# A change to a kernel

A Trainium2 kernel in raw Bass. Each change is traced through the code before it is run; then its result is given, and at the end why.

## The inputs

The reference program's inputs, by name, type and shape:

~~~text
x: float32 [4, 128, 64, 64]
L0_conv_Wq: float32 [128, 128]
L0_conv_bq: float32 [128]
L0_conv_Wk: float32 [128, 128]
L0_conv_bk: float32 [128]
L0_conv_Wv: float32 [128, 128]
L0_conv_bv: float32 [128]
L0_conv_Wo: float32 [128, 128]
L0_conv_bo: float32 [128]
L0_conv_gamma: float32 [128]
L0_conv_beta: float32 [128]
L1_conv_conv_spatial_w: float32 [128, 128, 3, 3]
L1_conv_conv_spatial_b: float32 [128]
L1_conv_conv_spectral_w: float32 [256, 256, 1, 1]
L1_conv_conv_spectral_b: float32 [256]
L1_conv_in_proj_w: float32 [512, 128]
L1_conv_conv1d_w: float32 [256, 1, 4]
L1_conv_conv1d_b: float32 [256]
L1_conv_x_proj_w: float32 [40, 256]
L1_conv_dt_proj_w: float32 [256, 8]
L1_conv_dt_proj_b: float32 [256]
L1_conv_A_log: float32 [256, 16]
L1_conv_D: float32 [256]
L1_conv_out_proj_w: float32 [128, 256]
~~~

## The kernel

This version passes the check below. Parts that the changes do not touch are left out, as marked.

~~~python
import numpy as np
import concourse.bass as bass
import concourse.mybir as mybir
from contextlib import ExitStack
F32, F32R = mybir.dt.float32, mybir.dt.float32r
ACT = mybir.ActivationFunctionType
ALU = mybir.AluOpType
AX = mybir.AxisListType
B, C, H, W = 4, 128, 64, 64
L = H * W
HEADS = 4
D = C // HEADS
SCALE = D ** -0.5
CH = 512
NCH = L // CH
NT = L // 128
PAIRS = NT // 2
QUADS = NT // 4
LN_EPS = 1e-5
LN_EXP = "natural_log_exp_and_others"
PARTS = 3 * D
SHIFT = PARTS + 2
def clear(nc, sems):
    def part(e, n):
        for s in sems[n::4]:
            e.sem_clear(s)
    with nc.Block() as block:
        @block.vector
        def _(dve):
            part(dve, 0)
        @block.scalar
        def _(act):
            part(act, 1)
        @block.tensor
        def _(pe):
            part(pe, 2)
        @block.gpsimd
        def _(pool):
            part(pool, 3)
NS = B * HEADS * NCH
PRE = -NCH - 2
NF = B * NCH
def projection_at(n):
    if n < 0:
        return n - PRE if n - PRE < NCH else None
    at = n % (HEADS * NCH) - 1
    if n < NS - HEADS * NCH and at % 3 == 0 and at // 3 < NCH:
        return (n // (HEADS * NCH) + 1) * NCH + at // 3
    return None
def finish_at(n):
    n -= 1
    if 0 <= n < NS and n // NCH % HEADS == HEADS - 1:
        return n // (HEADS * NCH) * NCH + n % NCH
    return None
def last_slot(f):
    return f // NCH * HEADS * NCH + (HEADS - 1) * NCH + f % NCH
def max_tiles(n, v):
    if n < 0:
        if n >= -NCH and v in (0, 2):
            return [(v // 2, 4 * (n + NCH) + i) for i in range(4)]
        return []
    return [(n + 2, 4 * v + i) for i in range(4)] if n + 2 < NS else []
def exp_tiles(n, v):
    return [(n, 4 * v + i) for i in range(4)] if 0 <= n < NS else []
def ring_positions():
    d, a = {}, {}
    def add(ring, key):
        ring[key] = len(ring)
# ... lines 69 to 95 left out
def layer0(nc, x, w, z_ext, nb=B):
    qk_split = nc.dram_tensor("qk_split", [B, 2, 2, C, L], F32, kind="Internal").ap()
    v_dram = nc.dram_tensor("v_dram", [B, HEADS, 128, NT * D], F32, kind="Internal").ap()
    d_at, a_at = ring_positions()
    with ExitStack() as ctx:
        def sb(name, shape, dt=F32):
            return ctx.enter_context(nc.sbuf_tensor(name, shape, dt))
        names = []
        def sem(name):
            s = ctx.enter_context(nc.semaphore(name))
            names.append(s)
            return s
        ps = ctx.enter_context(nc.psum_tensor("ps", [128, 8, CH], F32))
# ... lines 109 to 145 left out
            def _(sp):
                for i, name in enumerate(("Wq", "Wk", "Wv", "Wo")):
                    sp.dma_start(w_sb[:, i, :], w[name]).then_inc(loaded, 16)
                for i, name in enumerate(("bq", "bk", "bo", "gamma", "beta")):
                    sp.dma_start(bias[:, i:i + 1], w[name].rearrange("(c o) -> c o", o=1)).then_inc(loaded, 16)
                sp.dma_start(bv_sb[:, :], w["bv"].rearrange("(o c) -> o c", o=1).to_broadcast([128, C])).then_inc(loaded, 16)
                sp.dma_start(id_sb[:, :], w["ident"]).then_inc(loaded, 16)
                sp.dma_start(sel_d[:, :], w["sel_den"]).then_inc(loaded, 16)
                sp.wait_ge(zero_ready, 1)
                for b in range(B):
                    for at in (0, W + L):
                        sp.dma_start(z_ext[b, :, at:at + W], z_sb[:, 0:W]).then_inc(loaded, 16)
                sp.wait_ge(loaded, 16 * (12 + 2 * B))
            @block.gpsimd
            def _(pool):
                pool.memset(z_sb[:, 0:W], 0.0).then_inc(zero_ready, 1)
                pool.memset(ones_d[:, :], 1.0)
                pool.memset(eps[:, :], LN_EPS)
                pool.memset(ones_c[:, :], 1.0 / C)
            @block.vector
            def _(dve):
                for buf in range(2):
                    nc.vector.memset(k_st[PARTS:128, buf, :].bitcast(F32), 1.0)
                dve.wait_ge(loaded, 16 * (12 + 2 * B))
                for r in range(0, 128, D):
                    nc.vector.tensor_copy(sel_o[r:r + D, :], id_sb[r:r + D, r:r + D])
            @block.scalar
            def _(act):
                nc.scalar.preload_act_table_set(LN_EXP)
# ... lines 175 to 186 left out
        MAX_BANK, EXP_BANK, OUT_BANK, DEN_BANK = 0, 3, 6, 7
        def batch_of(n):
            return n // (HEADS * NCH)
        def chunk(c):
            return slice(c * CH, c * CH + CH)
        def d_bank(key):
            return ps[:, MAX_BANK + d_at[key] % 3, :]
        def a_bank(key):
            return ps[:, EXP_BANK + a_at[key] % 3, :]
        def den_rows(f):
            return 32 * (f % 4), f % NCH // 4
        with nc.Block() as block:
            @block.sync
            def _(sp):
                def load_split(dst, b, h, i, cols, done):
                    for k, part in enumerate(((0, 1, 0), (0, 0, 1))[i]):
                        sp.dma_start(dst[D * k:D * k + D, :].bitcast(F32), qk_split[b, i, part, D * h:D * h + D, cols]).then_inc(done, 16)
                def stored(p):
                    sp.wait_ge(split_stored[p % 2], 64 * (p // 2 + 1))
                def load_x(p):
                    if p >= 2:
                        sp.wait_ge(d_ready, d_at["value", p - 2] + 1)
                    sp.dma_start(xc[:, p % 2, :], x[p // NCH, :, chunk(p % NCH)]).then_inc(x_in[p % 2], 16)
# ... lines 210 to 219 left out
                def load_q(m):
                    if m >= 4:
                        sp.wait_ge(a_ready, a_at["exp", m - 4, NT - 1] + 1)
                    stored(batch_of(m) * NCH + m % NCH)
                    load_split(q_ring[:, m % 4, :], batch_of(m), m // NCH % HEADS, 0, chunk(m % NCH), q_in[m % 4])
                def load_k(g):
                    if g >= 2:
                        sp.wait_ge(a_ready, a_at["exp", g * NCH - NCH - 1, NT - 1] + 1)
                    if g % HEADS == 0:
                        stored(g // HEADS * NCH + NCH - 2)
                        stored(g // HEADS * NCH + NCH - 1)
                    load_split(k_st[:, g % 2, :], g // HEADS, g % HEADS, 1, slice(0, L), k_in[g % 2])
                def load_v(g):
                    if g >= 2:
                        sp.wait_ge(av_done, (g - 1) * NCH * PAIRS)
                    if g % HEADS == 0:
                        sp.wait_ge(v_stored, 16 * (g // HEADS * NCH + NCH))
                    sp.dma_start(v_ring[:, g % 2, :, :].rearrange("p t d -> p (t d)"), v_dram[g // HEADS, g % HEADS, :, :]
                                 ).then_inc(v_in[g % 2], 16)
# ... lines 239 to 246 left out
                def store_max(m):
                    sp.wait_ge(d_done, d_at["turn", m] + 1)
                    for part in range(2):
                        sp.dma_start(q_ring[PARTS + part:PARTS + part + 1, m % 4, :].bitcast(F32), mrow[:, m % 2, part, :].bitcast(F32)
                                     ).then_inc(mrow_stored[m % 2], 16)
                def store_z(f):
                    sp.wait_ge(z_ready, f + 1)
                    sp.dma_start(z_ext[f // NCH, :, W + f % NCH * CH:W + f % NCH * CH + CH], z_sb[:, :]).then_inc(z_stored, 16)
# ... lines 255 to 287 left out
            def _(pe):
                def d_room(key):
                    if d_at[key] >= 3:
                        pe.wait_ge(d_done, d_at[key] - 2)
                def a_room(key):
                    if a_at[key] >= 3:
                        pe.wait_ge(a_done, a_at[key] - 2)
# ... lines 295 to 305 left out
                def exp_tile(n, t):
                    if t == 0:
                        pe.wait_ge(mrow_stored[n % 2], 32 * (n // 2 + 1))
                    a_room(("exp", n, t))
                    nc.tensor.matmul(a_bank(("exp", n, t)), k_st[0:SHIFT, n // NCH % 2, 128 * t:128 * t + 128],
                                     q_ring[0:SHIFT, n % 4, :], start=True, stop=True).then_inc(a_ready, 1)
# ... lines 312 to 332 left out
                def turn_max(m):
                    pe.wait_ge(mneg_ready, m + 1)
                    d_room(("turn", m))
                    nc.tensor.transpose(d_bank(("turn", m))[0:4, 0:128], mneg[:, m % 2, :], id_sb[:, :]).then_inc(d_ready, 1)
                def project(p, i):
                    if i == 0:
                        pe.wait_ge(x_in[p % 2], 16 * (p // 2 + 1))
                    a_room(("proj", p, i))
                    nc.tensor.matmul(a_bank(("proj", p, i)), w_sb[:, i, :], xc[:, p % 2, :], start=True, stop=True).then_inc(a_ready, 1)
                def project_v(p):
                    d_room(("value", p))
                    for j in range(4):
                        ins = nc.tensor.matmul(d_bank(("value", p))[:, 128 * j:128 * j + 128], xc[:, p % 2, 128 * j:128 * j + 128],
                                               w_sb[:, 2, :], start=True, stop=True)
                    ins.then_inc(d_ready, 1)
                def spread_den(f):
                    row, half = den_rows(f)
                    pe.wait_ge(den_stored[f % 2], 16 * (last_slot(f) // 2 + 1))
                    a_room(("den", f))
                    nc.tensor.matmul(a_bank(("den", f)), sel_d[row:row + 16, :], denom[row:row + 16, half, :],
                                     start=True, stop=True).then_inc(a_ready, 1)
                def join_heads(f):
                    pe.wait_ge(out_read, last_slot(f) + 1)
                    d_room(("join", f))
                    for h in range(HEADS):
                        ins = nc.tensor.matmul(d_bank(("join", f))[D * h:D * h + D, :], sel_o[:, :],
                                               heads_out[:, h, chunk(f % NCH)], start=True, stop=True)
                    ins.then_inc(d_ready, 1)
                def out_proj(f):
                    pe.wait_ge(d_done, d_at["join", f] + 1)
                    d_room(("wo", f))
                    nc.tensor.matmul(d_bank(("wo", f)), w_sb[:, 3, :], normed[:, :], start=True, stop=True).then_inc(d_ready, 1)
                def mean(f):
                    pe.wait_ge(d_done, d_at["wo", f] + 1)
                    d_room(("mean", f))
                    nc.tensor.matmul(d_bank(("mean", f)), ones_c[:, :], y_sb[:, :], start=True, stop=True).then_inc(d_ready, 1)
                def variance(f):
                    pe.wait_ge(squared, f + 1)
                    a_room(("var", f))
                    nc.tensor.matmul(a_bank(("var", f)), ones_c[:, :], square[:, :], start=True, stop=True).then_inc(a_ready, 1)
                for n in range(PRE, NS + 2):
                    p, f, g = projection_at(n), finish_at(n), finish_at(n - 1)
# ... lines 375 to 404 left out
            def _(act):
                def ready(key):
                    act.wait_ge(a_ready, a_at[key] + 1)
# ... lines 408 to 415 left out
                def read_out(n):
                    act.wait_ge(av_done, n * PAIRS + PAIRS)
                    f = batch_of(n) * NCH + n % NCH
                    if n // NCH % HEADS == 0 and f >= NCH:
                        act.wait_ge(d_done, d_at["join", f - NCH] + 1)
                    nc.scalar.copy(heads_out[:, n // NCH % HEADS, chunk(n % NCH)], ps[:, OUT_BANK, :]).then_inc(out_read, 1)
                def add_bias(p, i):
                    ready(("proj", p, i))
                    if p:
                        act.wait_ge(split_ready, 2 * p + i - 1)
                    nc.scalar.activation(full[:, i, :], a_bank(("proj", p, i)), ACT.Identity, bias=bias[:, i:i + 1]).then_inc(a_done, 1)
# ... lines 427 to 433 left out
                def squares(f):
                    act.wait_ge(d_done, d_at["mean", f] + 1)
                    nc.scalar.activation(square[:, :], centred[:, :], ACT.Square).then_inc(squared, 1)
# ... lines 437 to 443 left out
                def affine(f):
                    act.wait_ge(scale_ready, f + 1)
                    if f:
                        act.wait_ge(z_stored, 16 * f)
                    nc.scalar.activation(z_sb[:, :], scaled[:, :], ACT.Identity, bias=bias[:, 4:5], scale=bias[:, 3:4]).then_inc(z_ready, 1)
# ... lines 449 to 465 left out
            @block.gpsimd
            def _(pool):
                for n in range(NS):
                    for u in range(PAIRS):
                        pool.wait_ge(a_done, a_at["exp", n, 2 * u + 1] + 1)
                        if n * PAIRS + u >= 8:
                            pool.wait_ge(sum_used, n * PAIRS + u - 7)
                        pool.tensor_tensor(sums[:, u % 8, :], exps[:, u % 4, 0:CH], exps[:, u % 4, CH:2 * CH], ALU.add).then_inc(summed, 1)
            @block.vector
            def _(dve):
                def ready(key):
                    dve.wait_ge(d_ready, d_at[key] + 1)
                def max_tile(m, t):
                    ready(("max", m, t))
                    nc.vector.tensor_reduce(mpart[:, m % 2, t % 4, t // 4:t // 4 + 1], d_bank(("max", m, t)), AX.X, ALU.max
                                            ).then_inc(d_done, 1)
                def join_max(m):
                    dve.wait_ge(d_done, d_at["max", m, NT - 1] + 1)
                    nc.vector.tensor_reduce(mneg[:, m % 2, :], mpart[:, m % 2, :, :], AX.X, ALU.max, negate=True).then_inc(mneg_ready, 1)
                def read_den(n):
                    dve.wait_ge(sum_used, n * PAIRS + PAIRS)
                    if n >= 2:
                        dve.wait_ge(den_stored[n % 2], 16 * (n // 2))
                    nc.vector.tensor_copy(den_parts[:, n % 2, :], ps[:, DEN_BANK, :]).then_inc(den_read, 1)
                def shift_rows(m):
                    ready(("turn", m))
                    if m >= 2:
                        dve.wait_ge(mrow_stored[m % 2], 32 * (m // 2))
                    nc.vector.tensor_copy(mrow[:, m % 2, 0, :], d_bank(("turn", m))[0:4, 0:128]).then_inc(mrow_hi, 1)
                    dve.wait_ge(mrow_hi, m + 1)
                    nc.vector.tensor_tensor(mrow[:, m % 2, 1, :], d_bank(("turn", m))[0:4, 0:128], mrow[:, m % 2, 0, :].bitcast(F32),
                                            ALU.subtract).then_inc(d_done, 1)
                def high(p, i):
                    dve.wait_ge(a_done, a_at["proj", p, i] + 1)
                    if p >= 2:
                        dve.wait_ge(split_stored[p % 2], 64 * (p // 2))
                    nc.vector.tensor_copy(hilo[:, p % 2, i, 0, :], full[:, i, :]).then_inc(made, 1)
                def low(p, i):
                    dve.wait_ge(made, 2 * p + i + 1)
                    nc.vector.tensor_tensor(hilo[:, p % 2, i, 1, :], full[:, i, :], hilo[:, p % 2, i, 0, :].bitcast(F32), ALU.subtract
                                            ).then_inc(split_ready, 1)
# ... lines 507 to 515 left out
                def normalise(f):
                    ready(("join", f))
                    dve.wait_ge(recip_ready, f + 1)
                    nc.vector.tensor_tensor(normed[:, :], d_bank(("join", f)), recip[:, :], ALU.mult).then_inc(d_done, 1)
                def add_x(f):
                    ready(("wo", f))
                    dve.wait_ge(f_in, 16 * f + 16)
                    nc.vector.scalar_tensor_tensor(y_sb[:, :], d_bank(("wo", f)), bias[:, 2:3], x_f[:, :], ALU.add, ALU.add
                                                   ).then_inc(d_done, 1)
                def centre(f):
                    ready(("mean", f))
                    if f:
                        dve.wait_ge(squared, f)
                    nc.vector.tensor_tensor(centred[:, :], y_sb[:, :], d_bank(("mean", f)), ALU.subtract).then_inc(d_done, 1)
                def scale(f):
                    dve.wait_ge(rstd_ready, f + 1)
                    if f:
                        dve.wait_ge(z_ready, f)
                    nc.vector.tensor_tensor(scaled[:, :], centred[:, :], rstd[:, :], ALU.mult).then_inc(scale_ready, 1)
                for n in range(PRE, NS + 2):
                    p, f, g = projection_at(n), finish_at(n), finish_at(n - 1)
# ... lines 537 to 563 left out
def denominators():
    m = np.zeros((4, 32, HEADS, D), np.float32)
    for h in range(HEADS):
        m[:, 4 * h:4 * h + 4, h] = 1
    return m.reshape(128, 128)
ST = 16
GC = 128 // ST
INNER = 2 * C
LC = 512
STEPS = L // LC
ROWS = LC // W
HALO = (ROWS + 2) * W
GROUPS = INNER // GC
RANK = 8
def layer1(nc, z_ext, w, out, nb=B):
    NIT = nb * STEPS
    dt_dram = nc.dram_tensor("dt_dram", [2, INNER, LC], F32, kind="Internal").ap()
    with ExitStack() as ctx:
        def sb(name, shape, dt=F32):
            return ctx.enter_context(nc.sbuf_tensor(name, shape, dt))
        names = []
        def sem(name):
            s = ctx.enter_context(nc.semaphore(name))
            names.append(s)
            return s
        ps = ctx.enter_context(nc.psum_tensor("ps1", [128, 8, CH], F32))
        U_BANK, Y_BANK, O_BANK, ITEM_BANK = 0, 4, 5, 6
        NU = 4
# ... lines 592 to 603 left out
        wout = sb("wout", [128, 2, C])
        cols = sb("cols", [128, 9])
# ... lines 606 to 608 left out
        hil0 = sb("hil0", [128, W])
# ... lines 610 to 612 left out
        xs = sb("xs", [128, 2, 2, LC])
        gz = sb("gz", [128, 2, 2, LC])
        s_u = sb("s_u", [128, 2, 4, LC], F32R)
# ... lines 616 to 619 left out
        stage_j = sb("stage_j", [128, ROWS, W])
        edt = sb("edt", [128, 2, LC])
        dt = sb("dt", [128, 2, LC])
        ux = sb("ux", [128, 2, LC])
        hi_u = sb("hi_u", [128, 2, LC], F32R)
        lo_u = sb("lo_u", [128, 2, LC], F32R)
        xd = sb("xd", [128, LC])
        yt = sb("yt", [128, 2, LC])
        NDA, NHH, NHC = 16, 8, 8
        d_a = sb("d_a", [128, NDA, LC])
        hh = sb("hh", [128, NHH, LC])
        hc = sb("hc", [128, NHC, LC])
        loaded, mixed, a_exp, carry_zero, row_zero, halved = [sem(n) for n in (
            "loaded1", "mixed", "a_exp", "carry_zero", "row_zero", "halved")]
        NLOAD = 15 * 16
        with nc.Block() as block:
            @block.sync
            def _(sp):
                for dst, src in (
                        (win[:, :], w["win"]), (xs[:, :, :, :].rearrange("p a b c -> p (a b c)")[:, 0:4 * INNER],
                                                w["taps"].rearrange("(o k) e -> o (k e)", o=1).to_broadcast([C, 4 * INNER])),
                        (wxd[:, :, :], w["wxd"]), (wdt[:, :], w["wdt"]), (sel_b[:, :], w["sel_b"]), (sel_c[:, :], w["sel_c"]),
                        (hh[:, 0:2, :].rearrange("p a b -> p (a b)"), w["sel_g"]), (sel_y[:, :, :], w["sel_y"]),
                        (wconv[:, :, :], w["wconv"]), (wspec[:, :, :], w["wspec"]), (hilb[:, :], w["hilb"]),
                        (hil0[:, :], w["hil0"].to_broadcast([128, W])), (wout[:, :, :], w["wout"]), (cols[:, :], w["cols"]),
                        (a_neg[:, :], w["a_log"])):
                    sp.dma_start(dst, src).then_inc(loaded, 16)
                sp.wait_ge(loaded, NLOAD)
            @block.gpsimd
            def _(pool):
                pool.memset(zp[:, :, :, :], 0.0)
                pool.memset(carry[:, :, :], 0.0)
                pool.memset(row0[:, :, :], 0.0).then_inc(row_zero, 1)
            @block.scalar
            def _(act):
                act.wait_ge(loaded, NLOAD)
                nc.scalar.activation(a_neg[:, :], a_neg[:, :], ACT.Exp).then_inc(a_exp, 1)
                act.wait_ge(a_exp, 1)
                nc.scalar.mul(a_neg[:, :], a_neg[:, :], -1.0)
            @block.vector
            def _(dve):
                dve.wait_ge(loaded, NLOAD)
                nc.vector.tensor_copy(sel_g[:, :, :].rearrange("p a b -> p (a b)"), hh[:, 0:2, :].rearrange("p a b -> p (a b)"))
                nc.vector.tensor_tensor(wtap[:, :, :],
                                        xs[:, :, :, :].rearrange("p a b c -> p (a b c)")[:, 0:4 * INNER].rearrange("p (k e) -> p k e", k=4),
                                        win[:, 0:INNER].rearrange("p (o e) -> p o e", o=1).to_broadcast([C, 4, INNER]), ALU.mult)
                RR, RI, IR, II = range(4)
                nc.vector.tensor_tensor(wmix[:, 0, :], wspec[:, RR, :], wspec[:, II, :], ALU.add)
                nc.vector.tensor_tensor(wmix[:, 1, :], wspec[:, RR, :], wspec[:, II, :], ALU.subtract)
                nc.vector.tensor_tensor(wmix[:, 2, :], wspec[:, IR, :], wspec[:, RI, :], ALU.subtract)
                nc.vector.tensor_tensor(wmix[:, 3, :], wspec[:, IR, :], wspec[:, RI, :], ALU.add).then_inc(mixed, 1)
                dve.wait_ge(mixed, 1)
                nc.vector.tensor_scalar_mul(wmix[:, :, :], wmix[:, :, :], 0.5).then_inc(halved, 1)
                dve.wait_ge(row_zero, 1)
                nc.vector.tensor_scalar(row0[:, 0, :], hil0[:, :], cols[:, 8:9], None, ALU.mult).then_inc(halved, 1)
                dve.wait_ge(halved, 2)
                nc.vector.tensor_tensor(wconv[:, 4, :], wconv[:, 4, :], wmix[:, 0, :], ALU.add)
                nc.vector.tensor_tensor(row0[:, 0, 0:1], row0[:, 0, 0:1], cols[:, 7:8], ALU.add)
# ... lines 678 to 685 left out
        XS, XD, DT, BI, CI, GATE, GI, NITEM = 0, 2, 3, 5, 6, 7, 9, 10
        G = GROUPS
        def ge(e, s, value):
            if value > 0:
                e.wait_ge(s, value)
        def column(g):
            half, jj, i = g // 16, g // 4 % 4, g % 4
            return 2 * half + i // 2, jj + 4 * (i % 2)
        def channels(g):
            half, jj, i = g // 16, g // 4 % 4, g % 4
            return 128 * half + 32 * i + GC * jj
        def steps(prepare, emit, tail):
            for g in range(G):
                prepare(0, 0, g)
            for it in range(NIT):
                emit(it, it % 2)
            tail()
        with nc.Block() as block:
            @block.sync
            def _(sp):
                def load(j):
                    p, b, lc = j % 2, j % NIT // STEPS, j % STEPS
                    if j >= 2:
                        sp.wait_ge(item, (j - 2) * NITEM + GI + 1)
                    ge(sp, flipped, 2 * j)
                    sp.dma_start(za[:, p, :], z_ext[b, :, bass.ds(lc * LC, HALO)]).then_inc(z_in, 16)
                    last = (STEPS - 1 - lc) * LC + W
                    sp.dma_start(stage_j[:, 0:ROWS - 1, :], z_ext[b, :, bass.ds(last + W, LC - W)].rearrange("c (h w) -> c h w", w=W)).then_inc(z_in, 16)
                    sp.dma_start(stage_j[:, ROWS - 1, :], z_ext[b, :, bass.ds((STEPS - lc) % STEPS * LC + W, W)]).then_inc(z_in, 16)
                def load_padded(j):
                    p, b, lc = j % 2, j // STEPS, j % STEPS
                    ge(sp, z_used, j - 1)
                    sp.dma_start(zp[:, p, :, 1:W + 1], z_ext[b, :, bass.ds(lc * LC, HALO)].rearrange("c (h w) -> c h w", w=W)).then_inc(zp_in, 16)
                def store(j, p):
                    b, lc = j // STEPS, j % STEPS
                    sp.wait_ge(o_full, j + 1)
                    sp.dma_start(out[b, :, bass.ds(lc * LC, LC)], o_sb[:, p, :]).then_inc((o_even, o_odd)[p], 16)
                def store_dt(j, p):
                    sp.wait_ge(dt_sum, j + 1)
                    sp.dma_start(dt_dram[p].rearrange("(h q) l -> q h l", h=2), dt[:, :, :]).then_inc(dt_stored, 16)
                def place_u(j, p):
                    ge(sp, u_rep, (j - 1) * G)
                    sp.wait_ge(hi_ready, j + 1)
                    for part in range(2):
                        a = slice(64 * part, 64 * part + 64)
                        sp.dma_start(s_u[a, p, part::2, :].bitcast(F32), hi_u[a, :, :].bitcast(F32)).then_inc(u_placed, 16)
                    sp.wait_ge(lo_ready, j + 1)
                    for part in range(2):
                        a, b = slice(64 * part, 64 * part + 64), slice(64 - 64 * part, 128 - 64 * part)
                        sp.dma_start(s_u[b, p, part::2, :].bitcast(F32), lo_u[a, :, :].bitcast(F32)).then_inc(u_placed, 16)
                def load_dt(j, p, g):
                    if g == 0:
                        sp.wait_ge(dt_stored, j * 16 + 16)
                    c = channels(g)
                    sp.dma_start(d_a[:, g % NDA, :], dt_dram[p, c:c + GC, :].rearrange("c (o l) -> c o l", o=1).to_broadcast([GC, ST, LC])
                                 ).then_inc(dt_in[g % NDA], 16)
                def emit(it, p):
                    for t in range(G):
                        if t == G - NDA:
                            store_dt(it + 1, 1 - p)
                        sp.wait_ge(scanned, it * G + t + 1)
                        if t + NDA < G:
                            load_dt(it, p, t + NDA)
                        else:
                            load_dt(it + 1, 1 - p, t + NDA - G)
                        if t == 18 and it:
                            store(it - 1, 1 - p)
                        if t == 27:
                            place_u(it + 1, 1 - p)
                        if t == 6 and it + 2 <= NIT:
                            load(it + 2)
                        if t == 8 and it + 1 < NIT:
                            load_padded(it + 1)
                load(0)
                load_padded(0)
                load(1)
                store_dt(0, 0)
                for g in range(NDA):
                    load_dt(0, 0, g)
                place_u(0, 0)
                for it in range(NIT):
                    emit(it, it % 2)
                store(NIT - 1, 1)
                sp.wait_ge(u_placed, 64 * (NIT + 1))
                sp.wait_ge(o_even, 16 * (NIT // 2))
                sp.wait_ge(o_odd, 16 * (NIT // 2))
                for i in range(NDA):
                    sp.wait_ge(dt_in[i], 16 * (NIT * G // NDA + 1))
                sp.wait_ge(z_in, 48 * (NIT + 1))
            @block.tensor
            def _(pe):
                def bank(n):
                    return ps[:, ITEM_BANK + n % 2, :]
                def begin(j, n):
                    ge(pe, item_read, j * NITEM + n - 1)
                def prepare(j, p, g):
                    if 1 <= g <= 7:
                        if g == 1:
                            pe.wait_ge(z_in, j * 48 + 48)
                        for n in (g - 1,) if g < 7 else (6, 7):
                            h, k = n // 4, n % 4
                            if k == 0:
                                begin(j, XS + h)
                            ins = nc.tensor.matmul(bank(XS + h), wtap[:, k, 128 * h:128 * h + 128],
                                                   za[:, p, W - 3 + k:W - 3 + k + LC], start=(k == 0), stop=(k == 3))
                            if k == 3:
                                ins.then_inc(item, 1)
                    elif g in (10, 11):
                        i = g - 10
                        if i == 0:
                            begin(j, XD)
                            pe.wait_ge(item_read, j * NITEM + XS + 2)
                        ins = nc.tensor.matmul(bank(XD), wxd[:, i, :], xs[:, p, i, :], start=(i == 0), stop=(i == 1))
                        if i == 1:
                            ins.then_inc(item, 1)
                    elif g in (14, 15):
                        n = DT + g - 14
                        begin(j, n)
                        pe.wait_ge(item_read, j * NITEM + XD + 1)
                        nc.tensor.matmul(bank(n), wdt[:, 128 * (g - 14):128 * (g - 14) + 128], xd[:, :], start=True, stop=True
                                         ).then_inc(item, 1)
                    elif g in (18, 19):
                        n = BI + g - 18
                        begin(j, n)
                        nc.tensor.matmul(bank(n), (sel_b, sel_c)[g - 18][:, :], xd[:, :], start=True, stop=True).then_inc(item, 1)
                    elif g in (22, 23):
                        n, h = GATE + g - 22, g - 22
                        begin(j, n)
                        nc.tensor.matmul(bank(n), win[:, INNER + 128 * h:INNER + 128 * h + 128], za[:, p, W:W + LC],
                                         start=True, stop=True).then_inc(item, 1)
                    elif g == 29:
                        begin(j, GI)
                        pe.wait_ge(flipped, j * 2 + 2)
                        for i in range(LC // 128):
                            o = bank(GI)[:, 128 * i:128 * i + 128]
                            nc.tensor.matmul(o, za[:, p, W + 128 * i:W + 128 * i + 128], wmix[:, 2, :], start=True, stop=False)
                            ins = nc.tensor.matmul(o, zj[:, p, 128 * i:128 * i + 128], wmix[:, 3, :], start=False, stop=True)
                        ins.then_inc(item, 1)
                def fill(it, p, n):
# ... lines 825 to 832 left out
                    else:
                        nc.tensor.matmul(o, wmix[:, 1, :], zj[:, p, :], start=False, stop=False).then_inc(z_used, 1)
                def fill_g(it, p):
                    for i in range(LC // 128):
                        nc.tensor.matmul(ps[:, O_BANK, 128 * i:128 * i + 128], g_t[:, p, 128 * i:128 * i + 128], hilb[:, :],
                                         start=False, stop=False)
                def sum_states(it, n):
                    pe.wait_ge(hc_ready, it * G + 4 * n + 4)
                    if n % 4 == 0:
                        ge(pe, y_added, it * 2 + n // 4)
                    for i in range(4):
                        ins = nc.tensor.matmul(ps[32 * i:32 * i + 32, Y_BANK, :], sel_y[:, n % 4, :], hc[:, (4 * n + i) % NHC, :],
                                               start=(n % 4 == 0), stop=(n % 4 == 3))
                    ins.then_inc(y_done, 1)
                def out_proj(it, i):
                    if i == 0:
                        pe.wait_ge(gated, it * 2 + 2)
                    ins = nc.tensor.matmul(ps[:, O_BANK, :], wout[:, i, :], yt[:, i, :], start=False, stop=(i == 1))
                    if i == 1:
                        ins.then_inc(o_ready, 1)
                def repeat_u(it, p, g):
                    s, j = column(g)
                    if g == 0:
                        pe.wait_ge(u_placed, it * 64 + 64)
                    ge(pe, scanned, it * G + g - NU + 1)
                    nc.tensor.matmul(ps[:, U_BANK + g % NU, :], sel_g[:, j, :], s_u[:, p, s, :], start=True, stop=True).then_inc(u_rep, 1)
                FILLS = (17, 20, 21, 21, 23, 25, 25, 26, 27, 27)
                def emit(it, p):
                    for g in range(G):
                        repeat_u(it, p, g)
                        prepare(it + 1, 1 - p, g)
                        if g in (0, 4) and it:
                            sum_states(it - 1, 6 + g // 4)
                        if g in (12, 13) and it:
                            out_proj(it - 1, g - 12)
                        for n in range(10):
                            if FILLS[n] == g:
                                fill(it, p, n)
                        if g == 30:
                            fill_g(it, p)
                        if g >= 8 and g % 4 == 0:
                            sum_states(it, g // 4 - 2)
                def tail():
                    sum_states(NIT - 1, 6)
                    sum_states(NIT - 1, 7)
                    for i in range(2):
                        out_proj(NIT - 1, i)
                steps(prepare, emit, tail)
            @block.scalar
            def _(act):
                def take(j, n):
                    act.wait_ge(item, j * NITEM + n + 1)
                    return ps[:, ITEM_BANK + n % 2, :]
                def silus(dst, j, n, bias):
                    for h in range(2):
                        nc.scalar.activation(dst[:, h, :], take(j, n + h), ACT.Silu, bias=bias(h)).then_inc(item_read, 1)
                    nc.scalar.preload_act_table_set(LN_EXP)
                def prepare(j, p, g):
                    if g == 3:
                        act.wait_ge(z_in, j * 48 + 48)
                        ge(act, z_used, j - 1)
                        zf = zj[:, p, :].rearrange("p (h w) -> p h w", w=W)
                        nc.scalar.copy(zf[:, :, 0:1], stage_j[:, ::-1, 0:1]).then_inc(flipped, 1)
                        nc.scalar.copy(zf[:, :, 1:W], stage_j[:, ::-1, W - 1:0:-1]).then_inc(flipped, 1)
                    elif g == 9:
                        ge(act, y_added, j * 2 - 2)
                        silus(xs[:, p, :, :], j, XS, lambda h: cols[:, h:h + 1])
                    elif g == 13:
                        nc.scalar.copy(xd[:, :], take(j, XD)).then_inc(item_read, 1)
                    elif g in (17, 18):
                        h = g - 17
                        if h == 0:
                            ge(act, u_prod, j)
                            ge(act, dt_stored, j * 16)
                        nc.scalar.activation(dt[:, h, :], take(j, DT + h), ACT.Relu, bias=cols[:, 2 + h:3 + h])
                        nc.scalar.activation(edt[:, h, :], take(j, DT + h), ACT.Abs, bias=cols[:, 2 + h:3 + h]).then_inc(item_read, 1)
                    elif g == 19:
                        act.wait_ge(item_read, j * NITEM + DT + 2)
                        nc.scalar.activation(edt[:, :, :], edt[:, :, :], ACT.Exp, scale=-1.0).then_inc(sp_log, 1)
                    elif g == 20:
                        act.wait_ge(sp_log, j * 2 + 1)
                        nc.scalar.activation(edt[:, :, :], edt[:, :, :], ACT.Ln, bias=1.0).then_inc(sp_log, 1)
                    elif g in (21, 22):
                        nc.scalar.copy((b_rep, c_rep)[g - 21][:, p, :], take(j, BI + g - 21)).then_inc(item_read, 1)
                    elif g == 23:
                        act.wait_ge(u_prod, j + 1)
                        ge(act, u_placed, j * 64)
                        nc.scalar.copy(hi_u[:, :, :], ux[:, :, :]).then_inc(hi_ready, 1)
                    elif g == 27:
                        ge(act, gated, j * 2 - 2)
                        silus(gz[:, p, :, :], j, GATE, lambda h: 0.0)
                    elif g == 31:
                        nc.scalar.copy(g_t[:, p, :], take(j, GI)).then_inc(item_read, 1)
                KEEP = 6
                def last_state(it, p, g):
                    act.wait_ge(scanned, it * G + g + 1)
                    s, j = column(g)
                    nc.scalar.copy(carry[:, it % STEPS + 1, s * 8 + j:s * 8 + j + 1],
                                   hh[:, g % NHH, LC - 1:LC]).then_inc(kept, 1)
                def decay(it, g):
                    s, j = column(g)
                    act.wait_ge(dt_in[g % NDA], it * (16 * G // NDA) + 16 * (g // NDA) + 16)
                    nc.scalar.activation(d_a[:, g % NDA, :], d_a[:, g % NDA, :], ACT.Exp,
                                         scale=a_neg[:, s * 8 + j:s * 8 + j + 1]).then_inc(da_ready, 1)
                def emit(it, p):
                    for g in range(G):
                        decay(it, g)
                        if g >= KEEP:
                            last_state(it, p, g - KEEP)
                        elif it:
                            last_state(it - 1, 1 - p, G + g - KEEP)
                        prepare(it + 1, 1 - p, g)
                        if g == 16 and it:
                            output(it - 1, 1 - p)
                def output(it, p):
                    act.wait_ge(o_ready, it + 1)
                    if it >= 2:
                        act.wait_ge((o_even, o_odd)[p], (it - p) * 8)
                    nc.scalar.activation(o_sb[:, p, :], ps[:, O_BANK, :], ACT.Identity, bias=cols[:, 6:7]).then_inc(o_copied, 1)
                def tail():
                    for g in range(G - KEEP, G):
                        last_state(NIT - 1, 1, g)
                    output(NIT - 1, 1)
                nc.scalar.preload_act_table_set(LN_EXP)
                steps(prepare, emit, tail)
            @block.vector
            def _(dve):
                def add_skip(it, p, half):
                    dve.wait_ge(y_done, it * 8 + 4 * half + 4)
                    ge(dve, o_ready, it)
                    nc.vector.scalar_tensor_tensor(yt[:, half, :], xs[:, p, half, :], cols[:, 4 + half:5 + half], ps[:, Y_BANK, :],
                                                   ALU.mult, ALU.add).then_inc(y_added, 1)
                def add_row(it, p):
                    dve.wait_ge(o_copied, it + 1)
                    nc.vector.tensor_tensor(o_sb[:, p, 0:W], o_sb[:, p, 0:W], row0[:, it % STEPS, :], ALU.add).then_inc(o_full, 1)
                def times_b(it, p, g):
                    dve.wait_ge(u_rep, it * G + g + 1)
                    if g == 0:
                        dve.wait_ge(item_read, it * NITEM + BI + 1)
                    bu = ps[:, U_BANK + g % NU, :]
                    nc.vector.tensor_tensor(bu, bu, b_rep[:, p, :], ALU.mult).then_inc(bu_ready, 1)
                def emit(it, p):
                    times_b(it, p, 0)
                    for g in range(G):
                        if g + 1 < G:
                            times_b(it, p, g + 1)
                        s, j = column(g)
                        dve.wait_ge(bu_ready, it * G + g + 1)
                        dve.wait_ge(da_ready, it * G + g + 1)
                        ge(dve, hc_ready, it * G + g - NHH + 1)
                        ge(dve, kept, it * G + g - NHH + 1)
                        nc.vector.tensor_tensor_scan(hh[:, g % NHH, :], d_a[:, g % NDA, :], ps[:, U_BANK + g % NU, :],
                                                     carry[:, it % STEPS, s * 8 + j:s * 8 + j + 1], ALU.mult, ALU.add).then_inc(scanned, 1)
                        if g == 21:
                            add_skip(it, p, 0)
                        if it:
                            if g == 5:
                                add_skip(it - 1, 1 - p, 1)
                            if g == 16:
                                add_row(it - 1, 1 - p)
                def tail():
                    add_skip(NIT - 1, 1, 1)
                    add_row(NIT - 1, 1)
                steps(lambda j, p, g: None, emit, tail)
            @block.gpsimd
            def _(pool):
                def gate(it, p, half):
                    pool.wait_ge(y_added, it * 2 + half + 1)
                    pool.tensor_tensor(yt[:, half, :], yt[:, half, :], gz[:, p, half, :], ALU.mult).then_inc(gated, 1)
                def prepare(j, p, g):
                    if g == 18:
                        pool.wait_ge(sp_log, j * 2 + 2)
                        pool.tensor_tensor(dt[:, :, :], dt[:, :, :], edt[:, :, :], ALU.add).then_inc(dt_sum, 1)
                    elif g == 19:
                        pool.wait_ge(dt_sum, j + 1)
                        pool.tensor_tensor(ux[:, :, :], dt[:, :, :], xs[:, p, :, :], ALU.mult).then_inc(u_prod, 1)
                    elif g == 23:
                        pool.wait_ge(hi_ready, j + 1)
                        ge(pool, u_placed, j * 64)
                        pool.tensor_tensor(lo_u[:, :, :], ux[:, :, :], hi_u[:, :, :].bitcast(F32), ALU.subtract).then_inc(lo_ready, 1)
                def emit(it, p):
                    for g in range(G):
                        pool.wait_ge(scanned, it * G + g + 1)
                        if g == 0:
                            pool.wait_ge(item_read, it * NITEM + CI + 1)
                        ge(pool, y_done, it * 8 + (g - NHC) // 4 + 1)
                        pool.tensor_tensor(hc[:, g % NHC, :], hh[:, g % NHH, :], c_rep[:, p, :], ALU.mult).then_inc(hc_ready, 1)
                        prepare(it + 1, 1 - p, g)
                        if g == 22:
                            gate(it, p, 0)
                        if g == 6 and it:
                            gate(it - 1, 1 - p, 1)
                def tail():
                    gate(NIT - 1, 1, 1)
                steps(prepare, emit, tail)
        clear(nc, names)
def hilbert():
    s = np.zeros(W)
    s[1:W // 2], s[W // 2 + 1:] = 1, -1
    return np.real(np.fft.ifft(1j * s[:, None] * np.fft.fft(np.eye(W), axis=0), axis=0))
def host(i):
# ... lines 1034 to 1063 left out
    w["hilb"] = np.kron(np.eye(2), hm.T).astype(f)
    w["hil0"] = c(hm[:, 0][None]).astype(f)
    w["wout"] = c(i["L1_conv_out_proj_w"].reshape(C, 2, 128).transpose(2, 1, 0))
    two = lambda v: v.reshape(2, 128).T
    w["cols"] = c(np.concatenate([two(i["L1_conv_conv1d_b"]), two(i["L1_conv_dt_proj_b"]), two(i["L1_conv_D"]),
                                  i["L1_conv_conv_spatial_b"][:, None], two(i["L1_conv_conv_spectral_b"])], 1))
    w["a_log"] = c(i["L1_conv_A_log"].reshape(GROUPS, 128).T)
    return w
def build(nc, x, l0, w, out):
    z_ext = nc.dram_tensor("z_ext", [B, C, L + 2 * W], F32, kind="Internal").ap()
    layer0(nc, x, l0, z_ext)
    layer1(nc, z_ext, w, out)
def kernel(**inputs):
# ... lines 1077 to 1087 left out
    aps = {n: nc.dram_tensor(n, v.shape, mybir.dt.from_np(v.dtype), kind="ExternalInput").ap() for n, v in arrays.items()}
    out = nc.dram_tensor("out", (B, C, L), F32, kind="ExternalOutput").ap()
# ... lines 1090 to 1093 left out
~~~

## The check

Each version is built for the chip and then run in the instruction-level simulator with its race detector on. The run must end, and the outputs must be finite and agree with the reference within bounds. A version can fail by a data race, a semaphore race, a deadlock, NaN or inf, wrong values, a read of memory that it has not written, or a refusal by the build. The simulator fills memory that was never written with NaN and refuses most reads of bytes that still belong to an earlier tile.

## Change 1, to the kernel above

~~~diff
--- before.py
+++ after.py
@@ -623,6 +623,7 @@
         ux = sb("ux", [128, 2, LC])
         hi_u = sb("hi_u", [128, 2, LC], F32R)
         lo_u = sb("lo_u", [128, 2, LC], F32R)
+        wskip = sb("wskip", [128, 2, 128])
         xd = sb("xd", [128, LC])
         yt = sb("yt", [128, 2, LC])
         NDA, NHH, NHC = 16, 8, 8
@@ -631,7 +632,7 @@
         hc = sb("hc", [128, NHC, LC])
         loaded, mixed, a_exp, carry_zero, row_zero, halved = [sem(n) for n in (
             "loaded1", "mixed", "a_exp", "carry_zero", "row_zero", "halved")]
-        NLOAD = 15 * 16
+        NLOAD = 16 * 16
         with nc.Block() as block:
             @block.sync
             def _(sp):
@@ -641,7 +642,7 @@
                         (wxd[:, :, :], w["wxd"]), (wdt[:, :], w["wdt"]), (sel_b[:, :], w["sel_b"]), (sel_c[:, :], w["sel_c"]),
                         (hh[:, 0:2, :].rearrange("p a b -> p (a b)"), w["sel_g"]), (sel_y[:, :, :], w["sel_y"]),
                         (wconv[:, :, :], w["wconv"]), (wspec[:, :, :], w["wspec"]), (hilb[:, :], w["hilb"]),
-                        (hil0[:, :], w["hil0"].to_broadcast([128, W])), (wout[:, :, :], w["wout"]), (cols[:, :], w["cols"]),
+                        (hil0[:, :], w["hil0"].to_broadcast([128, W])), (wout[:, :, :], w["wout"]), (cols[:, :], w["cols"]), (wskip[:, :, :], w["wskip"]),
                         (a_neg[:, :], w["a_log"])):
                     sp.dma_start(dst, src).then_inc(loaded, 16)
                 sp.wait_ge(loaded, NLOAD)
@@ -723,16 +724,6 @@
                 def store_dt(j, p):
                     sp.wait_ge(dt_sum, j + 1)
                     sp.dma_start(dt_dram[p].rearrange("(h q) l -> q h l", h=2), dt[:, :, :]).then_inc(dt_stored, 16)
-                def place_u(j, p):
-                    ge(sp, u_rep, (j - 1) * G)
-                    sp.wait_ge(hi_ready, j + 1)
-                    for part in range(2):
-                        a = slice(64 * part, 64 * part + 64)
-                        sp.dma_start(s_u[a, p, part::2, :].bitcast(F32), hi_u[a, :, :].bitcast(F32)).then_inc(u_placed, 16)
-                    sp.wait_ge(lo_ready, j + 1)
-                    for part in range(2):
-                        a, b = slice(64 * part, 64 * part + 64), slice(64 - 64 * part, 128 - 64 * part)
-                        sp.dma_start(s_u[b, p, part::2, :].bitcast(F32), lo_u[a, :, :].bitcast(F32)).then_inc(u_placed, 16)
                 def load_dt(j, p, g):
                     if g == 0:
                         sp.wait_ge(dt_stored, j * 16 + 16)
@@ -750,8 +741,6 @@
                             load_dt(it + 1, 1 - p, t + NDA - G)
                         if t == 18 and it:
                             store(it - 1, 1 - p)
-                        if t == 27:
-                            place_u(it + 1, 1 - p)
                         if t == 6 and it + 2 <= NIT:
                             load(it + 2)
                         if t == 8 and it + 1 < NIT:
@@ -762,11 +751,10 @@
                 store_dt(0, 0)
                 for g in range(NDA):
                     load_dt(0, 0, g)
-                place_u(0, 0)
                 for it in range(NIT):
                     emit(it, it % 2)
                 store(NIT - 1, 1)
-                sp.wait_ge(u_placed, 64 * (NIT + 1))
+                sp.wait_ge(u_placed, 32 * (NIT + 1))
                 sp.wait_ge(o_even, 16 * (NIT // 2))
                 sp.wait_ge(o_odd, 16 * (NIT // 2))
                 for i in range(NDA):
@@ -840,9 +828,10 @@
                     pe.wait_ge(hc_ready, it * G + 4 * n + 4)
                     if n % 4 == 0:
                         ge(pe, y_added, it * 2 + n // 4)
+                        nc.tensor.matmul(ps[:, Y_BANK, :], wskip[:, n // 4, :], xs[:, it % 2, n // 4, :], start=True, stop=False)
                     for i in range(4):
                         ins = nc.tensor.matmul(ps[32 * i:32 * i + 32, Y_BANK, :], sel_y[:, n % 4, :], hc[:, (4 * n + i) % NHC, :],
-                                               start=(n % 4 == 0), stop=(n % 4 == 3))
+                                               start=False, stop=(n % 4 == 3))
                     ins.then_inc(y_done, 1)
                 def out_proj(it, i):
                     if i == 0:
@@ -853,7 +842,8 @@
                 def repeat_u(it, p, g):
                     s, j = column(g)
                     if g == 0:
-                        pe.wait_ge(u_placed, it * 64 + 64)
+                        pe.wait_ge(hi_ready, it * 3 + 3)
+                        pe.wait_ge(u_placed, it * 32 + 32)
                     ge(pe, scanned, it * G + g - NU + 1)
                     nc.tensor.matmul(ps[:, U_BANK + g % NU, :], sel_g[:, j, :], s_u[:, p, s, :], start=True, stop=True).then_inc(u_rep, 1)
                 FILLS = (17, 20, 21, 21, 23, 25, 25, 26, 27, 27)
@@ -887,6 +877,18 @@
                     for h in range(2):
                         nc.scalar.activation(dst[:, h, :], take(j, n + h), ACT.Silu, bias=bias(h)).then_inc(item_read, 1)
                     nc.scalar.preload_act_table_set(LN_EXP)
+                def high(p, part):
+                    a = slice(64 * part, 64 * part + 64)
+                    nc.scalar.copy(s_u[a, p, part::2, :], ux[a, :, :]).then_inc(hi_ready, 1)
+                def place_low(j, p):
+                    act.wait_ge(lo_ready, j + 1)
+                    for part in range(2):
+                        a, b = slice(64 * part, 64 * part + 64), slice(64 - 64 * part, 128 - 64 * part)
+                        act.dma_start(s_u[b, p, part::2, :].bitcast(F32), lo_u[a, :, :].bitcast(F32)).then_inc(u_placed, 16)
+                def read_y(it, half):
+                    act.wait_ge(y_done, it * 8 + 4 * half + 4)
+                    ge(act, o_ready, it)
+                    nc.scalar.copy(yt[:, half, :], ps[:, Y_BANK, :]).then_inc(y_added, 1)
                 def prepare(j, p, g):
                     if g == 3:
                         act.wait_ge(z_in, j * 48 + 48)
@@ -916,8 +918,13 @@
                         nc.scalar.copy((b_rep, c_rep)[g - 21][:, p, :], take(j, BI + g - 21)).then_inc(item_read, 1)
                     elif g == 23:
                         act.wait_ge(u_prod, j + 1)
-                        ge(act, u_placed, j * 64)
+                        ge(act, lo_ready, j)
                         nc.scalar.copy(hi_u[:, :, :], ux[:, :, :]).then_inc(hi_ready, 1)
+                    elif g == 24:
+                        for part in range(2):
+                            high(p, part)
+                    elif g == 30:
+                        place_low(j, p)
                     elif g == 27:
                         ge(act, gated, j * 2 - 2)
                         silus(gz[:, p, :, :], j, GATE, lambda h: 0.0)
@@ -941,6 +948,10 @@
                             last_state(it, p, g - KEEP)
                         elif it:
                             last_state(it - 1, 1 - p, G + g - KEEP)
+                        if g == 23:
+                            read_y(it, 0)
+                        if g == 10 and it:
+                            read_y(it - 1, 1)
                         prepare(it + 1, 1 - p, g)
                         if g == 16 and it:
                             output(it - 1, 1 - p)
@@ -952,16 +963,12 @@
                 def tail():
                     for g in range(G - KEEP, G):
                         last_state(NIT - 1, 1, g)
+                    read_y(NIT - 1, 1)
                     output(NIT - 1, 1)
                 nc.scalar.preload_act_table_set(LN_EXP)
                 steps(prepare, emit, tail)
             @block.vector
             def _(dve):
-                def add_skip(it, p, half):
-                    dve.wait_ge(y_done, it * 8 + 4 * half + 4)
-                    ge(dve, o_ready, it)
-                    nc.vector.scalar_tensor_tensor(yt[:, half, :], xs[:, p, half, :], cols[:, 4 + half:5 + half], ps[:, Y_BANK, :],
-                                                   ALU.mult, ALU.add).then_inc(y_added, 1)
                 def add_row(it, p):
                     dve.wait_ge(o_copied, it + 1)
                     nc.vector.tensor_tensor(o_sb[:, p, 0:W], o_sb[:, p, 0:W], row0[:, it % STEPS, :], ALU.add).then_inc(o_full, 1)
@@ -983,15 +990,9 @@
                         ge(dve, kept, it * G + g - NHH + 1)
                         nc.vector.tensor_tensor_scan(hh[:, g % NHH, :], d_a[:, g % NDA, :], ps[:, U_BANK + g % NU, :],
                                                      carry[:, it % STEPS, s * 8 + j:s * 8 + j + 1], ALU.mult, ALU.add).then_inc(scanned, 1)
-                        if g == 21:
-                            add_skip(it, p, 0)
-                        if it:
-                            if g == 5:
-                                add_skip(it - 1, 1 - p, 1)
-                            if g == 16:
-                                add_row(it - 1, 1 - p)
+                        if g == 16 and it:
+                            add_row(it - 1, 1 - p)
                 def tail():
-                    add_skip(NIT - 1, 1, 1)
                     add_row(NIT - 1, 1)
                 steps(lambda j, p, g: None, emit, tail)
             @block.gpsimd
@@ -1007,8 +1008,8 @@
                         pool.wait_ge(dt_sum, j + 1)
                         pool.tensor_tensor(ux[:, :, :], dt[:, :, :], xs[:, p, :, :], ALU.mult).then_inc(u_prod, 1)
                     elif g == 23:
-                        pool.wait_ge(hi_ready, j + 1)
-                        ge(pool, u_placed, j * 64)
+                        pool.wait_ge(hi_ready, j * 3 + 1)
+                        ge(pool, u_placed, j * 32)
                         pool.tensor_tensor(lo_u[:, :, :], ux[:, :, :], hi_u[:, :, :].bitcast(F32), ALU.subtract).then_inc(lo_ready, 1)
                 def emit(it, p):
                     for g in range(G):
@@ -1067,6 +1068,9 @@
     two = lambda v: v.reshape(2, 128).T
     w["cols"] = c(np.concatenate([two(i["L1_conv_conv1d_b"]), two(i["L1_conv_dt_proj_b"]), two(i["L1_conv_D"]),
                                   i["L1_conv_conv_spatial_b"][:, None], two(i["L1_conv_conv_spectral_b"])], 1))
+    m = np.zeros((128, 2, 128), f)
+    m[p, :, p] = two(i["L1_conv_D"])
+    w["wskip"] = m
     w["a_log"] = c(i["L1_conv_A_log"].reshape(GROUPS, 128).T)
     return w
 def build(nc, x, l0, w, out):
~~~

### Trace

**Step 1. The hunks in order.**
- New `wskip` SBUF tile, [128, 2, 128] F32; `NLOAD` goes from 15 × 16 to 16 × 16, with one more load.
- SP loses `place_u` and its two call sites; its final wait becomes `u_placed` 32 × (NIT + 1).
- PE `sum_states` gains a `wskip` × `xs` matmul into Y_BANK with `start=True`; the four state matmuls become `start=False`.
- PE `repeat_u` waits on `hi_ready` 3·it + 3 and `u_placed` 32·it + 32.
- ACT gains `high`, `place_low` and `read_y`; the `hi_u` copy now waits on `lo_ready`. `prepare` gains branches g = 24 and 30.
- ACT `emit` calls `read_y(it, 0)` at g = 23 and `read_y(it - 1, 1)` at g = 10; its tail calls the second half.
- DVE loses `add_skip` at g = 21, at g = 5 and in the tail.
- Pool waits become `hi_ready` 3j + 1 and `u_placed` 32j.
- The host builds `w["wskip"]`.

**Step 2. Loads and host data.** The source tuple held 15 entries and now holds 16, so 256 matches. The setup block ends before PE reads `wskip`, and SP waits for the full count. `m[p, :, p]` has one slice between two index arrays, so it takes a (128, 2) right side if `p` is a 128-long range; `two(...)` gives (128, 2). The line defining `p` is left out (`host`), so that is not guessed at. The tile adds 1 KiB per partition and the total cannot be formed.

**Step 3. Does high writing `s_u` collide with earlier PE reads?** The removed `place_u` had `ge(sp, u_rep, (j - 1) * G)`. At emit(it), g = 24, ACT writes parity 1 - p, last read by `repeat_u` of iteration it - 1. Just before, `last_state(it, p, 18)` waits for `scanned` ≥ 32·it + 19. DVE's scans follow `times_b`, which waits on `u_rep`, so every PE read of iteration it - 1 has finished. The order holds through that chain. The DMA at g = 30 sits behind a later `scanned` wait. `high` writes rows 0–63 in columns 0::2 and rows 64–127 in 1::2; `place_low` writes rows 64–127 in 0::2 and rows 0–63 in 1::2. They are disjoint and together cover the tile.

**Step 4. Counts of `hi_ready`, `lo_ready`, `u_placed`.** Each j gives one increment at g = 23 and two at g = 24, all from ACT. Pool at j = 0 waits for 1, at j = 1 for 4; PE at it = 0 waits for 3, at it = 1 for 6. These agree. `hi_u` is overwritten after `ge(act, lo_ready, j)`, which covers its only remaining reader, Pool. Two DMAs of 16 give 32 per j, and every wait is for a complete pair, so mixed partial counts do no harm.

**Step 5. Can Pool overwrite `ux` while `high` reads it?** Pool writes the next `ux` at g = 19, after its g = 18 wait `sp_log` ≥ 2j + 2. ACT's second `sp_log` increment for that j comes at g = 20, after the previous j's `high`. The Trainium skill's page on TensorE gives ACT as strict FIFO, and the increment comes with a later ACT instruction's completion. This closes.

**Step 6. PSUM Y_BANK.** The `wskip` matmul writes 128 × 512 fp32, one bank, with `start=True`. The Trainium skill's PSUM page says such a matmul clears the bits over the bank on the written quadrants and then sets its own columns. The four 32-row matmuls with `start=False` therefore add to it in all four quadrants. The previous half must be read first: `ge(pe, y_added, it * 2 + n // 4)` stands before the new matmul. For `xs`, iteration it reads parity it % 2 while ACT prepares the other parity, and `prepare` of XD already made PE wait for both `xs` halves.

**Step 7. Who now supplies `y_added`, and when?** Only `read_y` on ACT increments it. Its waiters are PE (`sum_states`), Pool (`gate`), and ACT itself, in a line the diff leaves alone:
`elif g == 9: ge(act, y_added, j * 2 - 2)`.
That wait protected `xs` against `add_skip`, which ran on DVE, a separate instruction stream. Now the waiter and the producer share one stream, so the order of the calls matters.

First trip, it = 0, ACT:
- g = 9: `prepare(1, 1, 9)`, value 2·1 - 2 = 0, so `ge` emits nothing.
- g = 10: `it` is 0, so no `read_y`.
- g = 23: `read_y(0, 0)` waits for `y_done` ≥ 4. PE reaches that with `sum_states(0, 3)` at its g = 20, since the ACT reads of BANK items that PE needs by then came at ACT g = 17 and 18. `y_added` becomes 1.
- PE g = 24: `sum_states(0, 4)` waits for `y_added` ≥ 1, met.

Second trip, it = 1, ACT:
- g = 0 to 8: no `read_y` call.
- g = 9: `prepare(2, 0, 9)`, value 2·2 - 2 = 2. ACT waits for `y_added` ≥ 2 with the count at 1.
- g = 10: `read_y(0, 1)` would supply the second increment, but it lies behind the g = 9 wait in ACT's own stream.

**Step 8. Can anything else raise the count?** The DVE `add_skip` calls at g = 5 and in the tail are deleted, and Pool only waits on `y_added`. PE's `sum_states(0, 7)` at g = 4 makes `y_done` 8, which does not change `y_added`. The left-out parts named for this kernel include `fill`, a PE function; its visible part increments `z_used`, and nothing visible raises `y_added` there. The count stays at 1.

Other engines then stop too: Pool at g = 6 in `gate(0, 1, 1)` waits for `y_added` ≥ 2, and PE at g = 8 in `sum_states(1, 0)` waits for 2. ACT does reach g = 9: `last_state(1, 1, 3)` needs `scanned` 36, and Pool has produced `hc_ready` 39 before its gate, enough for those scans. Either way no engine can move the count.

**Step 9. Would the same hold on a later trip?** For general it ≥ 1, at g = 9 the need is 2·it, while ACT has issued 2·it - 1. The shortfall is one on every trip, so it is not a matter of timing.

**Step 10. Remaining places.** `yt` reuse: `read_y` keeps `ge(act, o_ready, it)`, which orders it after `out_proj`. The ACT reads and writes are 32-bit PSUM to SBUF copies and same-partition copies, legal for ACT; DMA from ACT is the hardware path and touches only SBUF. No earlier race shows in iteration 0.

**Step 11. Weighing.** The certain fault is ACT waiting at g = 9 of iteration 1 for an increment it issues itself at g = 10. No race, NaN or refusal was found ahead of it on the printed lines. The forecast is a deadlock in layer 1's second iteration.

Verdict before the run: it deadlocks (chance of passing: 3 in 100).

### Result

The version deadlocked.

~~~text
DeadlockException: Deadlock detected!
simulate(): machine quiescent with 31 timeline(s) still parked — deadlock:
  Core 0: ACT waits for an instruction of its own.
  Core 0: ACT is stuck at I-65913 (EventSemaphore, just before kernel.py:878): y_added (Sem170) is 1 and must be >= 2. ACT I-65923 (TensorCopy, kernel.py:891) would add 1, but comes 7 instructions after this wait, on the same engine; 62 more instructions would 
~~~

## Trying a fix

Step 7 found this fault. The message's `y_added` 1 against 2 is the g = 9 wait of iteration 1; I-65923, 7 instructions later, is `read_y(0, 1)` at g = 10. Calling it at g = 9, ahead of `prepare`, cures that. The message is cut.

~~~diff
--- before.py
+++ after.py
@@ -951,5 +951,5 @@
                         if g == 23:
                             read_y(it, 0)
-                        if g == 10 and it:
+                        if g == 9 and it:
                             read_y(it - 1, 1)
                         prepare(it + 1, 1 - p, g)
~~~

`read_y` now precedes `prepare` at g = 9, so `y_added` reaches 2·it first. It needs `y_done` 8·it from PE's g = 4, before PE's wait at g = 8. Pool, held at its g = 6 gate, has already given `hc_ready` 32·it + 7, which lets the needed scans run. The remaining risks are the left-out host line defining `p`, the values of the `wskip` product, and a hidden race around `s_u` or `ux`; the printed orders look sound. Chance of passing: 83 in 100.

The patched version passed the check.

The run confirms that the deadlock is gone and no other fault shows in the simulator; the patched version was not run on a chip. The patch cures the fault: the increment now precedes the wait in ACT's stream. It keeps the rest of the change. A call at g = 8 should serve too, though no run tested it.

## Why change 1 failed

An engine cannot pass a wait whose increment lies behind it in its own stream. The rule comes from the message and the code; the Trainium skill's TensorE page gives ACT strict FIFO. In the passing kernel the same wait stood on ACT, but `add_skip` incremented `y_added` on DVE, at g = 5, so ACT's block did not hold back the producer. A chip would hang likewise (not run).

The trace in hindsight. Steps 7 to 9 decided it, with the right cause. One detail is false: step 8 names `gate(0, 1, 1)`, but at it = 1 the parity passed is 1 - p = 0, so the call is `gate(0, 0, 1)`; its wait for 2 is right. Step 6 closed `xs` thinly: "iteration it reads parity it % 2 while ACT prepares the other parity" is true, but that parity is rewritten in iteration it + 1 at g = 9, and the step does not say what orders that write after the `wskip` reads. In the patched version `read_y(it, 1)`, called in iteration it + 1 just ahead of the write, waits for a `y_done` that PE raises after both reads; the wait on `item` in `take` orders them as well, since PE issues the XS matmuls that raise it after those reads. Step 2 rested on an unseen `p` in `host`, step 8 on left-out parts of `fill`. The patched version's pass supports the `wskip` data in the simulator.

To carry over. When a producer of a semaphore moves to another engine, find every wait on that semaphore already in that engine's stream and check that each required increment is issued before it. Where such a wait guarded a buffer, check also that the write is ordered after the engine that now reads the buffer.
